# A change to a kernel

A Trainium2 kernel in raw Bass. Each change is traced through the code before it is run; then its result is given, and at the end why.

## The inputs

The reference program's inputs, by name, type and shape:

~~~text
x: float32 [8, 512, 256]
ctx_1024: float32 [8, 512, 256]
mask_Bx1xSxS2_ik1: int32 [8, 1, 512, 512]
L0_attn_ln_w: float32 [256]
L0_attn_ln_b: float32 [256]
L0_attn_in_proj_w: float32 [1288, 256]
L0_attn_conv_w: float32 [768, 4]
L0_attn_conv_b: float32 [768]
L0_attn_dt_bias: float32 [8]
L0_attn_A_log: float32 [8]
L0_attn_D: float32 [8]
L0_attn_norm_w: float32 [512]
L0_attn_out_proj_w: float32 [256, 512]
L0_xattn_adj: float32 [512, 512]
L0_xattn_Wq: float32 [256, 256]
L0_xattn_bq: float32 [256]
L0_xattn_Wk: float32 [256, 256]
L0_xattn_bk: float32 [256]
L0_xattn_Wv: float32 [256, 256]
L0_xattn_bv: float32 [256]
L0_xattn_Wo: float32 [256, 256]
L0_xattn_bo: float32 [256]
L0_ffn_tile_sigs: float32 [8, 32]
L0_ffn_W: float32 [8, 256, 256]
L0_ffn_b: float32 [8, 256]
~~~

## The kernel

This version passes the check below. Parts that the changes do not touch are left out, as marked.

~~~python
from contextlib import ExitStack
import numpy as np
import concourse.bass as bass
from concourse import mybir
F32 = mybir.dt.float32
F32R = mybir.dt.float32r
I32 = mybir.dt.int32
U32 = mybir.dt.uint32
ALU = mybir.AluOpType
ACT = mybir.ActivationFunctionType
AX = mybir.AxisListType
P = 128
B, S, E = 8, 512, 256
C = S // P
KE = E // P
DI, DS, NH, HD, DC = 512, 128, 8, 64, 4
KI = DI // P
CT = (DI + 2 * DS) // P
AH, AD = 16, 16
HG = 4
G = AH // HG
VW = 32
UNITS = C * AH
GROUPS = C * G
HP = AH // 2
PRE = 3
RING = 4
LAG = 3
PV = HG + LAG
OUT = AH + LAG
EVAC_DVE = (1, 5, 7, 11, 15)
NT = 8
PD = 32
EPS = 1e-5
MASKED = -1e30
SEG = 32
SEGS = S // SEG + NT
BLOCKS = SEGS * SEG // P
PAIRS = BLOCKS * B // 2
BUFS = 5
ROW = B * E
RT = dict(slot=P, first=NT, seg_at=S // SEG, seg=SEGS, before=NT * NT, block_at=BLOCKS - 1, blk=BLOCKS, blk_slot=BLOCKS, pos1=C)
CONV_ORDER = (4, 5, 0, 1, 2, 3)
ROUTE_B = B - 2
ONCE = {"cwb": 0, "prep": 0, "rload": ROUTE_B, "r0": ROUTE_B, "r1": ROUTE_B, "r2": ROUTE_B, "r3": ROUTE_B}
def conv_split(b):
    return ((4, 1), (5, 0, 2, 3)) if b == 0 else ((4, 0, 2, 3), (5, 1))
TICKS = 20
STAGES = {
# ... lines 50 to 88 left out
FIRST = {
# ... lines 90 to 130 left out
LEAD = 96
SLOTS = LEAD + B * UNITS + 16
# ... lines 133 to 149 left out
WHEN = schedule()
M_BANKS = 2
S_BANKS = 3
M_TILES = {}
# ... lines 154 to 163 left out
def build(nc, t):
    ctx = ExitStack()
    with ctx:
        def sb(name, shape, dt=F32):
            return ctx.enter_context(nc.sbuf_tensor(name, shape, dt))
        def sem(name):
            return ctx.enter_context(nc.semaphore(name))
        q_d = nc.dram_tensor("q_d", (B, C, 2, E, P), F32, kind="Internal").ap()
        k_d = nc.dram_tensor("k_d", (B, 2, E, S), F32, kind="Internal").ap()
        x2_d = nc.dram_tensor("x2_d", (S, ROW), F32, kind="Internal").ap()
# ... lines 174 to 179 left out
        wz = sb("wz", [P, KE, DI])
        wdt = sb("wdt", [P, KE, NH])
        wout = sb("wout", [P, KI, E])
        wq, wk, wv, wo = (sb(n, [P, KE, E]) for n in ("wq", "wk", "wv", "wo"))
        lnw, lnb = sb("lnw", [P, KE]), sb("lnb", [P, KE])
        cw, cb = sb("cw", [P, CT, DC]), sb("cb", [P, CT])
        dtb, nega = sb("dtb", [P, C, NH]), sb("nega", [P, NH])
        alog = sb("alog", [P, NH])
        dsk = sb("dsk", [P, NH])
        nw = sb("nw", [P, KI])
        bq, bk = sb("bq", [P, KE]), sb("bk", [P, KE])
        bvb, bob = sb("bvb", [P, E]), sb("bob", [P, E])
        x_in = sb("x_in", [P, C, E])
        ctx_in = sb("ctx_in", [P, KE, S])
        st, mv, ve, rs = sb("st", [P, C, 6]), sb("mv", [P, C, 2]), sb("ve", [P, C, 2]), sb("rs", [P, C, 2])
        xnr = sb("xnr", [P, 2, C, E])
        xn, xr = xnr[:, 0, :, :], xnr[:, 1, :, :]
        x1, xq = sb("x1", [P, C, E]), xr
        xnT = sb("xnT", [P, KE, S])
        pre = sb("pre", [P, PRE, DC - 1 + S])
        xc = sb("xc", [P, CT, S])
        th, sq = sb("th", [P, 2, S]), sb("sq", [P, DI])
        zt, zs = sb("zt", [P, 2, DI]), sb("zs", [P, DI])
        dts = sb("dts", [P, 8, C, NH])
        dt, dA = sb("dt", [P, C, NH]), sb("dA", [P, C, NH])
        ecum = sb("ecum", [P, 2, C, NH])
        L = sb("L", [P, NH, P])
# ... lines 207 to 212 left out
        ygT = sb("ygT", [P, KI, P])
        tap = ygT
        state = sb("state", [P, NH, HD])
        sdec = state
        ss, se, rr = sb("ss", [P, 1]), sb("se", [P, 1]), sb("rr", [P, 1])
        st2, mv2, ve2, r2 = sb("st2", [P, 6]), sb("mv2", [P, 2]), sb("ve2", [P, 1]), sb("r2", [P, 1])
        kf = zt
        kp = sb("kp", [P, 2, KE, S], F32R)
        xqT, qf = sb("xqT", [P, KE, P]), sb("qf", [P, KE, P])
        qp = sb("qp", [P, 2, KE, P], F32R)
        vas = [sb(f"va_{i}", [P, C, AH, VW]) for i in range(2)]
        ams = [sb(f"am_{i}", [P, C, S]) for i in range(2)]
        q_st = sb("q_st", [P, 2, HP, P], F32R)
        k_st = sb("k_st", [P, HP, S], F32R)
        T = sb("T", [P, RING, S])
        nmx = sb("nmx", [P, RING])
        PT = sb("PT", [P, 2, HG, C, P])
        OTs = sb("OTs", [P, S])
        rden = sb("rden", [P, AH])
        On = sb("On", [P, 2, AH, AD])
        OnT = sb("OnT", [P, KE, P])
        row_of, expert_of = sb("row_of", [P, BLOCKS], I32), sb("expert_of", [P, BLOCKS], I32)
        seg_expert = sb("seg_expert", [1, SEGS], I32)
        flat = PT[:, :, :, :, :].rearrange("p o h k i -> p (o h k i)")
        rt = kp[:, :, :, :].rearrange("p o k s -> p (o k s)").bitcast(F32)[:, 528:528 + sum(RT.values())]
        w_f = flat[:, 0:KE * NT * E].rearrange("p (k t e) -> p k t e", k=KE, t=NT)
        x_f = [kp[:, :, :, :].rearrange("p o k s -> p (o k s)").bitcast(F32), xnr[:, :, :, :].rearrange("p o c e -> p (o c e)"),
               xc[:, :, :].rearrange("p c s -> p (c s)")[:, 0:ROW], vas[1][:, :, :, :].rearrange("p c h v -> p (c h v)"),
               T[:, :, :].rearrange("p r s -> p (r s)")]
        seg_w = [ap[:, :, :].rearrange("p c s -> p (c s)").rearrange("p (j k e) -> p j k e", j=P // SEG, k=KE) for ap in ams]
        b_f = vas[0][:, :, :, :].rearrange("p c h v -> p (c h v)")[:, 0:BLOCKS * E].rearrange("p (k e) -> p k e", e=E)
        n_f, t_f = zt, xnT
        small = ti[:, :, :].rearrange("p h d -> p (h d)").rearrange("p (b n) -> p b n", b=2)
        st_f, mv_f = small[:, :, 0:6 * B], small[:, :, 6 * B:8 * B]
        ve_f, r_f = small[:, :, 8 * B:9 * B], small[:, :, 9 * B:10 * B]
        pm = [ctx.enter_context(nc.psum_tensor(f"pm{i}", [P, 512], F32)) for i in range(M_BANKS)]
        ps = [ctx.enter_context(nc.psum_tensor(f"ps{i}", [P, 512], F32)) for i in range(S_BANKS)]
        pt = [ctx.enter_context(nc.psum_tensor(f"pt{i}", [P, 512], F32)) for i in range(2)]
        po = ctx.enter_context(nc.psum_tensor("po", [P, 512], F32))
        ident_in, ln_in, w_in, consts, kv_in, more_consts = (sem(n) for n in ("ident_in", "ln_in", "w_in", "consts", "kv_in", "more_consts"))
        m_full = [sem(f"m_full{k}") for k in range(M_BANKS)]
        m_read = [sem(f"m_read{k}") for k in range(M_BANKS)]
        setup = {n: sem(f"setup_{n}") for n in ("act", "dve", "pool", "scaled")}
        PER = dict(
            x_loaded=16, ctx_loaded=16, mask_loaded0=16, mask_loaded1=16, stats=C, mean_var=C, var_eps=2, rstd=1, normed=C, ln_x=C, residual=1,
            conv_pool=0, tap_product=0, conv_dve=0, tanh=CT, silu=CT, z_tanh=C, dt_step=12, dt_exp=1, dt_series=2, dt_ready=4, gram_masked=C, decay_mask=2 * C, L=2 * C,
            weights=C, x_dt=C, x_decayed=C - 1, x_D=C, y_inter=C - 1, y_gated=C, sumsq=C, meansq=C, gate_rstd=C, state_decayed=C - 2,
            stats2=C, mean_var2=C, var_eps2=C, rstd2=C, query_normed=C, x1_bias=C, k_high=2, k_low=2, q_biased=C, q_high=C, q_low=C,
            v_half=2, mask_bias=C, score_bias=16, k_out=16 * 4, q_out=16 * 4 * C,
            k_in0=16 * 8, k_in1=16 * 8, k_in2=16 * 8, k_in3=16 * 8, q_in0=16 * 16, q_in1=16 * 16, score=UNITS, row_max=UNITS, probs=UNITS, turned=UNITS, evac_act=C * (AH - len(EVAC_DVE)), evac_dve=C * len(EVAC_DVE),
            pv=GROUPS, sums_out=C, sums_turned=C, recip=C, heads_normed=C,
            x2_out0=16 * 2, x2_out1=16 * 2)
        sems = {n: sem(n) for n in PER}
        def at(name, b, k):
            return max(b * PER[name] + k, 0)
        def tile(name, b):
            return M_TILES.get((name, b), 0)
        def bank(name, b):
            return pm[tile(name, b) % M_BANKS]
        def full(name, b):
            return m_full[tile(name, b) % M_BANKS]
        def read(name, b):
            return m_read[tile(name, b) % M_BANKS]
        def latest(names, b):
            return max((n for n in names if (n, b) in M_TILES), key=lambda n: M_TILES[n, b], default=names[0])
        def full_at(name, b):
            return tile(name, b) // M_BANKS + 1 if b >= 0 else 0
        def read_at(name, b):
            return full_at(name, b)
        def free_at(name, b):
            return tile(name, b) // M_BANKS
# ... lines 284 to 295 left out
        LEFT, RIGHT, OH, ST = 0, 800, 960, 1000
        def column(ap, n):
            return ap[:, :], t[n].rearrange("(k p) -> p k", p=P)
        def matrix(ap, n):
            return ap[:, :, :], t[n].rearrange("(k p) n -> p k n", p=P)
        def row(ap, n):
            return ap, t[n].partition_broadcast(P)
# ... lines 303 to 310 left out
        def total(which):
            return 16 * sum(1 for _, s_ in sp_loads + act_loads + kv_loads + more_loads if s_ is which)
        def unit(u):
            return u // AH, u % AH
        def evac_by(u):
            return "evac_dve" if u % AH in EVAC_DVE else "evac_act"
        def evac_at(u):
            return u // AH * (len(EVAC_DVE) if u % AH in EVAC_DVE else AH - len(EVAC_DVE)) + sum(1 for w in range(u % AH + 1) if (w in EVAC_DVE) == (u % AH in EVAC_DVE))
        def mt_order(mt):
            return CONV_ORDER.index(mt)
        def conv_by(mt, b):
            return "conv_pool" if mt in conv_split(b)[0] else "conv_dve"
        def conv_nth(mt, b):
            e = mt not in conv_split(b)[0]
            return sum(len(conv_split(i)[e]) for i in range(b)) + conv_split(b)[e].index(mt)
        def taps_at(mt, b, taps):
            return DC * conv_nth(mt, b) + taps if b >= 0 else 0
        with nc.allow_non_contiguous_dma("vectors of weights, once"), nc.Block() as block:
            @block.sync
            def _(sp):
                def load_x(b):
                    sp.dma_start(x_in[:, :, :], t["x"][b * S:(b + 1) * S, :].rearrange("(c p) e -> p c e", p=P)).then_inc(sems["x_loaded"], 16)
                def load_ctx(b):
                    sp.dma_start(ctx_in[:, :, :], t["ctxT"][b * E:(b + 1) * E, :].rearrange("(k p) s -> p k s", p=P)).then_inc(sems["ctx_loaded"], 16)
                def load_mask(b):
                    sp.dma_start(ams[b % 2][:, :, :].bitcast(I32), t["mask"][b * S:(b + 1) * S, :].rearrange("(c p) s -> p c s", p=P)).then_inc(sems[f"mask_loaded{b % 2}"], 16)
                def k_in(b, g):
                    for r, hl in enumerate((0, 1, 0, 1)):
                        src = k_d[b, hl, g * HG * AD:(g + 1) * HG * AD, :].rearrange("(n h d) s -> h d n s", h=2, d=AD)
                        for h in range(2):
                            sp.dma_start(k_st[(4 * h + r) * AD:(4 * h + r + 1) * AD, HG // 2 * g:HG // 2 * (g + 1), :].bitcast(F32),
                                         src[h]).then_inc(sems[f"k_in{g}"], 16)
                def q_in(b, c):
                    for r, hl in enumerate((0, 0, 1, 1)):
                        src = q_d[b, c, hl].rearrange("(n h d) s -> h d n s", h=2, d=AD)
                        for h in range(2):
                            sp.dma_start(q_st[(4 * h + r) * AD:(4 * h + r + 1) * AD, c % 2, :, :].bitcast(F32), src[h]).then_inc(sems[f"q_in{c % 2}"], 16)
                load_x(0)
                for (dst, src), loaded in sp_loads:
                    sp.dma_start(dst, src).then_inc(loaded, 16)
                load_ctx(0)
                for (dst, src), loaded in kv_loads + more_loads:
                    sp.dma_start(dst, src).then_inc(loaded, 16)
                load_mask(0)
                load_mask(1)
                def m(stg, b):
                    k = stg[0]
                    if k == "ln2r" and b + 1 < B:
                        sp.wait_ge(sems["normed"], at("normed", b, C))
                        sp.wait_ge(sems["residual"], at("residual", b, 1))
                        load_x(b + 1)
                    if k == "rload":
                        sp.wait_ge(sems["k_out"], at("k_out", b, 16 * 4))
                        sp.dma_start(pos_e, t["pe"]).then_inc(route_loads, 16)
                        sp.dma_start(sig_e, t["sigs"]).then_inc(route_loads, 16)
                        sp.dma_start(rt, t["rt"]).then_inc(route_loads, 16)
                    if k == "mask" and b >= 2:
                        sp.wait_ge(sems["row_max"], at("row_max", b - 1, 0))
                        load_mask(b)
                    if k == "ksplit":
                        sp.wait_ge(sems["k_low"], at("k_low", b, 2))
                        sp.wait_ge(sems["k_high"], at("k_high", b, 2))
                        for hl in range(2):
                            for kt in range(KE):
                                sp.dma_start(k_d[b, hl, kt * P:(kt + 1) * P, :], kp[:, hl, kt, :].bitcast(F32)).then_inc(sems["k_out"], 16)
                    if stg == ("v", 1) and b + 1 < B:
                        last = latest([("k", 0), ("k", 1), ("v", 0), ("v", 1)], b)
                        sp.wait_ge(full(last, b), full_at(last, b))
                        load_ctx(b + 1)
                    if k == "qsplit":
                        c = stg[1]
                        sp.wait_ge(sems["q_low"], at("q_low", b, c + 1))
                        sp.wait_ge(sems["q_high"], at("q_high", b, c + 1))
                        for hl in range(2):
                            for kt in range(KE):
                                sp.dma_start(q_d[b, c, hl, kt * P:(kt + 1) * P, :], qp[:, hl, kt, :].bitcast(F32)).then_inc(sems["q_out"], 16)
                    if k == "kin":
                        g = stg[1]
                        sp.wait_ge(sems["k_out"], at("k_out", b, 16 * 4))
                        sp.wait_ge(sems["score"], at("score", b, -AH + HG * (g + 1)))
                        k_in(b, g)
                    if k == "qin":
                        c = stg[1]
                        sp.wait_ge(sems["q_out"], at("q_out", b, 16 * 4 * (c + 1)))
                        sp.wait_ge(sems["score"], at("score", b, AH * (c - 1)))
                        q_in(b, c)
                    if k == "op":
                        q = stg[1]
                        sp.wait_ge(read(stg, b), read_at(stg, b))
                        sp.dma_start(x2_d[q * P:(q + 1) * P, b * E:(b + 1) * E], x1[:, q, :]).then_inc(sems[f"x2_out{q % 2}"], 16)
                for s_ in range(SLOTS):
                    for stg, b in WHEN["sp"][s_]:
                        m(stg, b)
                sp.wait_ge(sems["pv"], at("pv", B, 0))
                sp.dma_start(w_f, t["w_f"].rearrange("(k p) t e -> p k t e", p=P)).then_inc(step["f_w"], 16)
                for i in range(BUFS):
                    sp.wait_ge(f_out[i], 16 * len(range(i, BLOCKS, BUFS)))
            @block.tensor
            def _(pe):
                def mm(out, lhsT, rhs, first, last):
                    return pe.matmul(out, lhsT, rhs, start=first, stop=last)
                def m(stg, b):
# ... lines 413 to 417 left out
                    if b == 0 and k == "cum":
                        pe.wait_ge(consts, total(consts))
                        pe.wait_ge(setup["dve"], 2)
                    if b == 0 and k in ("k", "v"):
                        pe.wait_ge(kv_in, total(kv_in))
                    if b == 0 and k == "z":
                        pe.wait_ge(more_consts, total(more_consts))
                    if b == 0 and k in ("seg", "x1", "q2"):
                        pe.wait_ge(setup["scaled"], 2 + KI)
                    if k == "lnT":
                        pe.wait_ge(sems["normed"], at("normed", b, C))
# ... lines 429 to 455 left out
                    if k == "cum":
                        pe.wait_ge(read(("cum",), b), free_at(("cum",), b))
                        pe.wait_ge(sems["dt_ready"], at("dt_ready", b, 4))
                        mm(bank(("cum",), b)[:, 0:C * NH], triu[:, :], dA[:, :, :].rearrange("p c h -> p (c h)"), True, True)
                        mm(bank(("cum",), b)[:, C * NH:2 * C * NH], ones[:, :], dA[:, :, :].rearrange("p c h -> p (c h)"), True, True).then_inc(full(("cum",), b), 1)
                    if k == "k":
                        pe.wait_ge(sems["ctx_loaded"], at("ctx_loaded", b, 16))
# ... lines 463 to 482 left out
                    if k == "gx":
# ... lines 484 to 487 left out
                        mm(bank(("gb", c), b)[:, 0:P], xc[:, 4, cs], xc[:, 5, cs], True, True)
                        pe.transpose(bank(("gb", c), b)[:, P:2 * P], xc[:, 4, cs], ident[:, :]).then_inc(full(("gb", c), b), 1)
                        pe.wait_ge(read(("xt", c), b), free_at(("xt", c), b))
                        for kt in range(KI):
                            ins = pe.transpose(bank(("xt", c), b)[:, kt * P:(kt + 1) * P], xc[:, kt, cs], ident[:, :])
                        ins.then_inc(full(("xt", c), b), 1)
                    if k == "inter":
                        c = stg[1]
                        if c:
                            pe.wait_ge(read(("inter", c), b), free_at(("inter", c), b))
                            pe.wait_ge(read(("state", c - 1), b), read_at(("state", c - 1), b))
                            mm(bank(("inter", c), b)[:, :], xc[:, 5, c * P:(c + 1) * P], state[:, :, :].rearrange("p h d -> p (h d)"), True, True).then_inc(full(("inter", c), b), 1)
                    if k == "intra":
                        c = stg[1]
# ... lines 502 to 507 left out
                    if k == "state":
                        c = stg[1]
                        if c < C - 1:
                            pe.wait_ge(read(("state", c), b), free_at(("state", c), b))
                            pe.wait_ge(sems["x_decayed"], at("x_decayed", b, c + 1))
                            pe.wait_ge(read(("gb", c), b), read_at(("gb", c), b))
                            mm(bank(("state", c), b)[:, :], Bt[:, :], xw[:, :, :].rearrange("p h d -> p (h d)"), True, True).then_inc(full(("state", c), b), 1)
                    if k == "o":
                        c = stg[1]
# ... lines 517 to 572 left out
                    if k == "op":
                        q = stg[1]
                        pe.wait_ge(read(stg, b), free_at(stg, b))
                        pe.wait_ge(read(("ot", q), b), read_at(("ot", q), b))
                        for kt in range(KE):
                            ins = mm(bank(stg, b)[:, 0:E], OnT[:, kt, :], wo[:, kt, :], kt == 0, kt == KE - 1)
                        ins.then_inc(full(stg, b), 1)
                def score(a, u):
                    qt, h = unit(u)
                    if h == 0:
                        pe.wait_ge(sems[f"q_in{qt % 2}"], at(f"q_in{qt % 2}", a, 16 * 8 * (qt // 2 + 1)))
                    if qt == 0 and h % HG == 0:
                        pe.wait_ge(sems[f"k_in{h // HG}"], at(f"k_in{h // HG}", a, 16 * 8))
                    pe.wait_ge(sems["row_max"], at("row_max", a, u + 1 - S_BANKS))
                    half = slice(h % 2 * P // 2, (h % 2 + 1) * P // 2)
                    pe.matmul(ps[(a * UNITS + u) % S_BANKS][:, :], q_st[half, qt % 2, h // 2, :], k_st[half, h // 2, :], start=True, stop=True,
                              tile_position=(h % 2 * P // 2, 0)).then_inc(sems["score"], 1)
                def turn(a, u):
                    pe.wait_ge(sems["probs"], at("probs", a, u + 1))
                    pe.wait_ge(sems[evac_by(u - 2)], at(evac_by(u - 2), a, evac_at(u - 2)))
                    for kt in range(C):
                        ins = pe.transpose(pt[u % 2][:, kt * P:(kt + 1) * P], T[:, u % RING, kt * P:(kt + 1) * P], ident[:, :])
                    ins.then_inc(sems["turned"], 1)
                def pv(a, n):
                    g = n % G
                    if n == 0:
                        pe.wait_ge(sems["v_half"], at("v_half", a, 2))
                        for j in range(2):
                            pe.wait_ge(read(("v", j), a), read_at(("v", j), a))
                    for u in range(HG * n, HG * (n + 1)):
                        if u == HG * (n + 1) - 1 or evac_by(u) != evac_by(HG * (n + 1) - 1):
                            pe.wait_ge(sems[evac_by(u)], at(evac_by(u), a, evac_at(u)))
                    if g == 0:
                        pe.wait_ge(sems["heads_normed"], at("heads_normed", a, n // G))
                    for kt in range(C):
                        for hh in range(HG):
                            ins = pe.matmul(po[VW * hh:VW * (hh + 1), g * P:(g + 1) * P], vas[a % 2][:, kt, g * HG + hh, :], PT[:, n % 2, hh, kt, :],
                                            start=(kt == 0), stop=(kt == C - 1), tile_position=(0, VW * hh), skip_group_check=True)
                    ins.then_inc(sems["pv"], 1)
                def turn_out(a, qt):
                    pe.wait_ge(sems["sums_out"], at("sums_out", a, qt + 1))
                    for g in range(G):
                        ins = pe.transpose(po[:, g * P:(g + 1) * P], OTs[:, g * P:(g + 1) * P], ident[:, :])
                    ins.then_inc(sems["sums_turned"], 1)
                for s_ in range(SLOTS):
                    a, u = divmod(s_ - LEAD, UNITS)
                    if 0 <= a < B and u % 2 == 0:
                        score(a, u)
                        score(a, u + 1)
                    a, v = divmod(s_ - LEAD - LAG, UNITS)
                    if 0 <= a < B:
                        turn(a, v)
                    a, v = divmod(s_ - LEAD - PV, UNITS)
                    if 0 <= a < B and v % HG == 0:
                        pv(a, v // HG)
# ... lines 628 to 653 left out
            def _(act):
                for (dst, src), loaded in act_loads:
                    act.dma_start(dst, src).then_inc(loaded, 16)
                def m(stg, b):
                    k = stg[0]
                    if b == 0 and k == "lnT":
                        act.wait_ge(ln_in, total(ln_in))
                    if b == 0 and k == "bc":
                        act.wait_ge(setup["dve"], 3)
                    if b == 0 and k == "k":
                        act.wait_ge(kv_in, total(kv_in))
                    if b == 0 and k == "q2":
                        act.wait_ge(setup["scaled"], 2 + KI)
                    if k == "lnT":
                        last = latest([("bc", i) for i in range(CT)] + [("z", c) for c in range(C)], b - 1)
# ... lines 669 to 672 left out
                    if k == "dt1":
                        act.wait_ge(sems["dt_step"], at("dt_step", b, 2))
                        act.activation(dts[:, 2, :, :], dts[:, 1, :, :], ACT.Exp, scale=-1.0).then_inc(sems["dt_exp"], 1)
                        if b == 0:
                            act.wait_ge(consts, total(consts))
                            act.activation(nega[:, :], alog[:, :], ACT.Exp).then_inc(setup["act"], 1)
                            act.wait_ge(setup["act"], 1)
                            act.mul(nega[:, :], nega[:, :], -1.0).then_inc(setup["act"], 1)
                    if k == "bc":
                        act.wait_ge(full(stg, b), full_at(stg, b))
                        i = mt_order(stg[1])
                        was, of = CONV_ORDER[i - PRE], b if i >= PRE else b - 1
                        if of >= 0:
                            act.wait_ge(sems[conv_by(was, of)], taps_at(was, of, DC))
                        act.copy(pre[:, i % PRE, DC - 1:], bank(stg, b)[:, :]).then_inc(read(stg, b), 1)
                    if k == "z":
                        act.wait_ge(full(stg, b), full_at(stg, b))
# ... lines 690 to 723 left out
                    if k == "gate":
                        c = stg[1]
                        if b == 0 and c == 0:
                            act.wait_ge(setup["scaled"], 2 + KI)
                        act.wait_ge(sems["meansq"], at("meansq", b, c))
                        act.wait_ge(sems["y_gated"], at("y_gated", b, c + 1))
# ... lines 730 to 746 left out
                    if k == "q2":
                        c = stg[1]
                        act.wait_ge(full(("q", c), b), full_at(("q", c), b))
                        act.wait_ge(sems["q_low"], at("q_low", b, c))
                        act.activation(qf[:, 0, :], bank(("q", c), b)[:, 0:P], ACT.Identity, bias=bq[:, 0:1], scale=AD ** -0.5).then_inc(sems["q_biased"], 1)
                        act.activation(qf[:, 1, :], bank(("q", c), b)[:, P:2 * P], ACT.Identity, bias=bq[:, 1:2], scale=AD ** -0.5).then_inc(read(("q", c), b), 1)
                    if k == "r0":
                        act.wait_ge(route_loads, 16 * 3)
# ... lines 755 to 763 left out
                def silu(b, mt):
                    act.wait_ge(sems[conv_by(mt, b)], taps_at(mt, b, DC))
                    act.wait_ge(sems["silu"], at("silu", b, mt_order(mt) - 1))
                    act.activation(th[:, mt_order(mt) % 2, :], xc[:, mt, :], ACT.Tanh).then_inc(sems["tanh"], 1)
                def evac(a, v):
                    n = v // HG
                    act.wait_ge(sems["turned"], at("turned", a, v + 1))
                    act.wait_ge(sems["pv"], at("pv", a, n - 1))
                    act.copy(PT[:, n % 2, v % HG, :, :].rearrange("p k i -> p (k i)"), pt[v % 2][:, :]).then_inc(sems["evac_act"], 1)
                def take_sums(a, qt):
                    act.wait_ge(sems["pv"], at("pv", a, G * (qt + 1)))
                    act.wait_ge(sems["sums_turned"], at("sums_turned", a, qt))
                    act.copy(OTs[:, :], po[:, :]).then_inc(sems["sums_out"], 1)
                def exp(a, u):
                    act.wait_ge(sems["row_max"], at("row_max", a, u + 1))
                    act.activation(T[:, u % RING, :], T[:, u % RING, :], ACT.Exp, bias=nmx[:, u % RING:u % RING + 1], scale=-1.0).then_inc(sems["probs"], 1)
# ... lines 780 to 791 left out
                def place(k):
                    act.wait_ge(step["f_product"], B // 2 * max(0, k - 1))
                    for j in range(P // SEG):
                        expert = act.value_load(seg_expert[0:1, P // SEG * k + j:P // SEG * k + j + 1], min_val=0, max_val=NT - 1)
                        act.copy(seg_w[k % 2][:, j, :, :], w_f[:, :, bass.ds(expert, 1), :].rearrange("p k o e -> p k (o e)")).then_inc(step["f_placed"], 1)
# ... lines 797 to 807 left out
            def route(dve, stg, b):
                def then(ins):
                    ins.then_inc(step["f_routed"], 1)
                    routed[0] += 1
                    dve.wait_ge(step["f_routed"], routed[0])
                def view(at_, *shape):
                    n = int(np.prod(shape))
                    ap = tmp[:, at_:at_ + n]
                    return ap.rearrange("p (a b) -> p a b", b=shape[-1]) if len(shape) == 2 else ap
                def over(ap, shape, axis):
                    letters = {1: "p (o a) -> p o a", 2: "p (a o) -> p a o"}[axis]
                    return ap.rearrange(letters, o=1).broadcast_to(shape)
# ... lines 820 to 834 left out
                if stg[0] == "r2":
# ... lines 836 to 840 left out
                    then(dve.tensor_tensor(before, over(segs, [P, NT, NT], 1), rcol["before"].rearrange("p (a b) -> p a b", b=NT), ALU.mult))
# ... lines 842 to 855 left out
                    then(dve.tensor_tensor(right, over(rcol["blk"], [P, C, BLOCKS], 1), over(block, [P, C, BLOCKS], 2), ALU.is_equal))
                    dve.tensor_tensor(right, right, over(rcol["pos1"], [P, C, BLOCKS], 2), ALU.mult).then_inc(step["f_tables"], 1)
                    seg_n, slot_n = view(ST + 280, SEGS, NT), view(ST + 480, BLOCKS, NT)
                    seg_f, slot_f = view(ST + 540, SEGS), view(ST + 570, BLOCKS)
# ... lines 860 to 862 left out
                    then(dve.tensor_copy(seg_expert[0:1, :], seg_f[0:1, :]))
                    then(dve.tensor_tensor(slot_n, over(ends, [P, BLOCKS, NT], 1), over(rcol["blk_slot"], [P, BLOCKS, NT], 2), ALU.is_le))
                    then(dve.tensor_reduce(slot_f, slot_n, AX.X, ALU.add))
                    then(dve.tensor_scalar(slot_f, slot_f, float(NT - 1), None, ALU.min))
                    then(dve.tensor_copy(expert_of[:, :], slot_f))
                if stg[0] == "r3":
                    held, empty = view(ST + 580, BLOCKS), view(ST + 590, BLOCKS)
                    then(dve.tensor_scalar(empty, product[:, 0:BLOCKS], 0.0, 1e6, ALU.is_equal, ALU.mult))
                    dve.scalar_tensor_tensor(held, product[:, 0:BLOCKS], -1.0, empty, ALU.add, ALU.add).then_inc(read(stg, b), 1)
                    dve.wait_ge(read(stg, b), read_at(stg, b))
                    dve.tensor_copy(row_of[:, :], held).then_inc(step["f_rows"], 1)
            @block.vector
            def _(dve):
                dve.memset(nhalf[:, :], -0.5).then_inc(setup["dve"], 1)
                dve.memset(ones[:, :], 1.0).then_inc(setup["dve"], 1)
                dve.memset(pre[:, :, 0:DC - 1], 0.0).then_inc(setup["dve"], 1)
                def m(stg, b):
                    k = stg[0]
                    if k == "cwb":
                        dve.wait_ge(consts, total(consts))
                        dve.tensor_scalar(cw[:, :, :], cw[:, :, :], 0.5, None, ALU.mult).then_inc(setup["dve"], 1)
                        dve.tensor_scalar(cb[:, :], cb[:, :], 0.5, None, ALU.mult).then_inc(setup["dve"], 1)
                    if k == "prep":
                        dve.wait_ge(more_consts, total(more_consts))
                        dve.tensor_scalar(bq[:, :], bq[:, :], AD ** -0.5, None, ALU.mult).then_inc(setup["scaled"], 1)
                        dve.tensor_copy(stril[:, :], sq[:, 0:P]).then_inc(setup["scaled"], 1)
                        for kt in range(KI):
                            dve.tensor_scalar(wout[:, kt, :], wout[:, kt, :], nw[:, kt:kt + 1], 0.5, ALU.mult, ALU.mult).then_inc(setup["scaled"], 1)
                    if k in ("r1", "r2", "r3"):
                        route(dve, stg, b)
                    if b == 0 and k == "v":
                        dve.wait_ge(kv_in, total(kv_in))
                        dve.wait_ge(setup["pool"], 4)
                    if b == 0 and k == "dt1":
                        dve.wait_ge(consts, total(consts))
                    if b == 0 and stg == ("dt2", 3):
                        dve.wait_ge(setup["act"], 2)
                    if b == 0 and k == "conv":
                        dve.wait_ge(setup["dve"], 5)
                    if k == "ln1":
                        dve.wait_ge(sems["x_loaded"], at("x_loaded", b, 16))
                        for c in range(C):
                            dve.bn_stats(st[:, c, :], x_in[:, c, :]).then_inc(sems["stats"], 1)
                        dve.wait_ge(sems["ln_x"], at("ln_x", b, 0))
                        for c in range(C):
# ... lines 908 to 912 left out
                    if k == "ln2":
# ... lines 914 to 916 left out
                        for c in range(C):
                            dve.tensor_scalar(xn[:, c, :], x_in[:, c, :], mv[:, c, 0:1], rs[:, c, 1:2], ALU.subtract, ALU.mult).then_inc(sems["normed"], 1)
                    if k == "ln2r":
                        if b:
                            dve.wait_ge(full(("xqT", C - 1), b - 1), full_at(("xqT", C - 1), b - 1))
                        for c in range(C):
                            dve.tensor_scalar(xr[:, c, :], x_in[:, c, :], mv[:, c, 0:1], rs[:, c, 0:1], ALU.subtract, ALU.mult).then_inc(sems["ln_x"], 1)
                    if k == "dt1":
                        dve.wait_ge(sems["dt_ready"], at("dt_ready", b, 0))
# ... lines 926 to 929 left out
                        def step(ins):
                            ins.then_inc(sems["dt_step"], 1)
# ... lines 932 to 972 left out
                    if k == "v":
                        j = stg[1]
                        dve.wait_ge(full(("v", j), b), full_at(("v", j), b))
                        if j == 0:
                            dve.wait_ge(sems["pv"], at("pv", b - 1, 0))
                        for i in range(2):
                            ins = dve.tensor_tensor(vas[b % 2][:, 2 * j + i, :, 0:AD], bank(("v", j), b)[:, i * E:(i + 1) * E].rearrange("p (h d) -> p h d", d=AD),
# ... lines 980 to 1018 left out
                    if k == "intra":
# ... lines 1020 to 1025 left out
                        src = ti if c else xD
                        dve.tensor_tensor(ti[:, :, :], v3(bank(("intra", c), b)[:, :]), src[:, :, :], ALU.add).then_inc(read(("intra", c), b), 1)
                    if k == "state":
                        if c < C - 1:
# ... lines 1030 to 1095 left out
                def conv(b, mt):
                    src = pre[:, mt_order(mt) % PRE, :]
                    last = latest([("gb", C - 1), ("xt", C - 1), ("inter", C - 1)], b - 1)
                    dve.wait_ge(full(last, b - 1), full_at(last, b - 1))
                    dve.wait_ge(read(("bc", mt), b), read_at(("bc", mt), b))
                    dve.tensor_scalar(xc[:, mt, :], src[:, 0:S], cw[:, mt, 0:1], cb[:, mt:mt + 1], ALU.mult, ALU.add).then_inc(sems["conv_dve"], 1)
                    for j in range(1, DC):
                        dve.wait_ge(sems["conv_dve"], taps_at(mt, b, j))
                        dve.scalar_tensor_tensor(xc[:, mt, :], src[:, j:j + S], cw[:, mt, j:j + 1], xc[:, mt, :], ALU.mult, ALU.add).then_inc(sems["conv_dve"], 1)
                def silu(b, mt):
                    i = mt_order(mt)
                    dve.wait_ge(sems["tanh"], at("tanh", b, i + 1))
                    dve.scalar_tensor_tensor(xc[:, mt, :], th[:, i % 2, :], 1.0, xc[:, mt, :], ALU.add, ALU.mult).then_inc(sems["silu"], 1)
                def take_max(a, u):
                    qt, h = unit(u)
                    if u == 0:
                        dve.wait_ge(sems["score_bias"], at("score_bias", a, 16))
                    dve.wait_ge(sems["turned"], at("turned", a, u + 1 - RING))
                    dve.wait_ge(sems["score"], at("score", a, u + 1))
                    dve.tensor_tensor_reduce(T[:, u % RING, :], ps[(a * UNITS + u) % S_BANKS][:, :], ams[a % 2][:, qt, :], -1.0, 3e38, ALU.add, ALU.min, nmx[:, u % RING:u % RING + 1]).then_inc(sems["row_max"], 1)
                def evac(a, v):
                    n = v // HG
                    dve.wait_ge(sems["turned"], at("turned", a, v + 1))
                    dve.wait_ge(sems["pv"], at("pv", a, n - 1))
                    dve.tensor_copy(PT[:, n % 2, v % HG, :, :].rearrange("p k i -> p (k i)"), pt[v % 2][:, :]).then_inc(sems["evac_dve"], 1)
                def norm_heads(a, qt):
                    dve.wait_ge(sems["sums_turned"], at("sums_turned", a, qt + 1))
                    if qt >= 2:
                        dve.wait_ge(full(("ot", qt - 2), a), full_at(("ot", qt - 2), a))
                    else:
                        dve.wait_ge(full(("ot", qt + 2), a - 1), full_at(("ot", qt + 2), a - 1))
                    po3 = po[:, :].rearrange("p (h v) -> p h v", h=AH)
                    dve.reciprocal(rden[:, :], po3[:, :, AD]).then_inc(sems["recip"], 1)
                    dve.wait_ge(sems["recip"], at("recip", a, qt + 1))
                    dve.tensor_tensor(On[:, qt % 2, :, :], po3[:, :, 0:AD], rden[:, :].rearrange("p (h o) -> p h o", o=1).broadcast_to([P, AH, AD]),
                                      ALU.mult).then_inc(sems["heads_normed"], 1)
# ... lines 1132 to 1143 left out
                def stats(k, rows):
                    if rows[0] == 0:
                        dve.wait_ge(f_in[k % BUFS], 16 * (k // BUFS + 1))
                        dve.wait_ge(step["f_normed"], B * max(0, k - 1))
                    for j in rows:
                        dve.bn_stats(st_f[:, k % 2, 6 * j:6 * (j + 1)], x_f[k % BUFS][:, j * E:(j + 1) * E]).then_inc(step["f_stats"], 1)
                    for j in rows:
                        dve.wait_ge(step["f_stats"], B * k + j + 1)
                        dve.bn_aggr(mv_f[:, k % 2, 2 * j:2 * j + 2], st_f[:, k % 2, 6 * j:6 * (j + 1)]).then_inc(step["f_mean_var"], 1)
                    if rows[-1] == B - 1:
                        dve.wait_ge(step["f_mean_var"], B * (k + 1))
                        dve.tensor_scalar(ve_f[:, k % 2, :].rearrange("p (j o) -> p j o", o=1), mv_f[:, k % 2, :].rearrange("p (j o) -> p j o", o=2)[:, :, 1:2], EPS, None, ALU.add).then_inc(step["f_var_eps"], 1)
                stats(0, range(B))
                for m_ in range(PAIRS + 2):
                    k, n = m_ // (B // 2), m_ % (B // 2)
                    if m_ < PAIRS:
                        dve.wait_ge(step["f_rstd"], k + 1)
                        dve.wait_ge(step["f_turned"], max(0, m_ - 1))
                        for j in (2 * n, 2 * n + 1):
                            dve.tensor_scalar(n_f[:, m_ % 2, j % 2 * E:(j % 2 + 1) * E], x_f[k % BUFS][:, j * E:(j + 1) * E], mv_f[:, k % 2, 2 * j:2 * j + 1], r_f[:, k % 2, j:j + 1],
                                              ALU.subtract, ALU.mult).then_inc(step["f_normed"], 1)
                        if k + 1 < BLOCKS:
                            stats(k + 1, (2 * n, 2 * n + 1))
                    if m_ >= 2:
                        w = m_ - 2
                        dve.wait_ge(step["f_biased"], w + 1)
                        dve.wait_ge(step["f_product"], w + 1)
                        two = x_f[w // (B // 2) % BUFS][:, w % (B // 2) * 2 * E:(w % (B // 2) + 1) * 2 * E]
                        dve.tensor_tensor(two, ps[w % 2][:, :], two, ALU.add).then_inc(step["f_sum"], 1)
            @block.gpsimd
            def _(pool):
                for i in range(2):
                    pool.memset(vas[i][:, :, :, :], 0.0).then_inc(setup["pool"], 1)
                    pool.wait_ge(setup["pool"], 2 * i + 1)
                    pool.memset(vas[i][:, :, :, AD:AD + 1], 1.0).then_inc(setup["pool"], 1)
                def conv(b, mt):
                    src, n = pre[:, mt_order(mt) % PRE, :], conv_nth(mt, b)
                    if b == 0:
                        pool.wait_ge(setup["dve"], 5)
                    last = latest([("gb", C - 1), ("xt", C - 1), ("inter", C - 1)], b - 1)
                    pool.wait_ge(full(last, b - 1), full_at(last, b - 1))
                    pool.wait_ge(full(("out", C - 1), b - 1), full_at(("out", C - 1), b - 1))
                    pool.wait_ge(read(("bc", mt), b), read_at(("bc", mt), b))
                    pool.tensor_scalar(xc[:, mt, :], src[:, 0:S], cw[:, mt, 0:1], cb[:, mt:mt + 1], ALU.mult, ALU.add).then_inc(sems["conv_pool"], 1)
                    for j in range(1, DC):
                        pool.wait_ge(sems["conv_pool"], DC * n + j if j > 1 else DC * n)
                        pool.tensor_scalar(tap[:, :, :].rearrange("p k i -> p (k i)"), src[:, j:j + S], cw[:, mt, j:j + 1], 0.0, ALU.mult, ALU.add).then_inc(sems["tap_product"], 1)
                        pool.wait_ge(sems["conv_pool"], DC * n + j)
                        pool.wait_ge(sems["tap_product"], (DC - 1) * n + j)
                        pool.tensor_tensor(xc[:, mt, :], xc[:, mt, :], tap[:, :, :].rearrange("p k i -> p (k i)"), ALU.add).then_inc(sems["conv_pool"], 1)
                def m(stg, b):
                    k = stg[0]
# ... lines 1196 to 1200 left out
                    if k == "ln2r":
                        pool.wait_ge(sems["ln_x"], at("ln_x", b, C))
                        pool.tensor_tensor(xr[:, :, :], x_in[:, :, :], xr[:, :, :], ALU.add).then_inc(sems["residual"], 1)
                    if k == "conv":
                        conv(b, stg[1])
# ... lines 1206 to 1256 left out
                        pool.tensor_tensor(r2[:, :], ve2[:, :], nhalf[:, 0:1], ALU.pow).then_inc(sems["rstd2"], 1)
                    if k == "xq":
                        c = stg[1]
                        pool.wait_ge(sems["query_normed"], at("query_normed", b, c + 1))
                        pool.tensor_tensor(x1[:, c, :], x1[:, c, :], bob[:, :], ALU.add).then_inc(sems["x1_bias"], 1)
                for s_ in range(SLOTS):
                    for stg, b in WHEN["pool"][s_]:
                        m(stg, b)
                def gather(k):
                    pool.indirect_dma_start(x_f[k % BUFS], None, x2_d, bass.IndirectOffsetOnAxis(row_of[:, k:k + 1].bitcast(U32), 0),
                                            bounds_check=S - 1, oob_is_err=False).then_inc(f_in[k % BUFS], 16)
                pool.wait_ge(step["f_rows"], 1)
                pool.wait_ge(sems["pv"], at("pv", B - 1, 0))
                for k in range(BLOCKS):
                    pool.indirect_dma_start(b_f[:, k, :], None, t["b_f"], bass.IndirectOffsetOnAxis(expert_of[:, k:k + 1].bitcast(U32), 0),
                                            bounds_check=NT - 1, oob_is_err=False).then_inc(step["f_b"], 16)
                pool.wait_ge(sems["x2_out0"], at("x2_out0", B, 0))
                pool.wait_ge(sems["x2_out1"], at("x2_out1", B, 0))
                for k in range(BUFS):
                    gather(k)
                pool.wait_ge(step["f_b"], 16 * BLOCKS)
                def rstd(k):
                    pool.wait_ge(step["f_var_eps"], k + 1)
                    pool.tensor_tensor(r_f[:, k % 2, :], ve_f[:, k % 2, :], nhalf[:, 0:B], ALU.pow).then_inc(step["f_rstd"], 1)
                def scatter(k):
                    pool.wait_ge(step["f_sum"], B // 2 * (k + 1))
                    pool.indirect_dma_start(t["out"], bass.IndirectOffsetOnAxis(row_of[:, k:k + 1].bitcast(U32), 0), x_f[k % BUFS], None,
                                            bounds_check=S - 1, oob_is_err=False).then_inc(f_out[k % BUFS], 16)
                rstd(0)
                for m_ in range(PAIRS):
                    k, n = m_ // (B // 2), m_ % (B // 2)
                    pool.wait_ge(step["f_normed"], 2 * (m_ + 1))
                    rows = x_f[k % BUFS][:, 2 * n * E:2 * (n + 1) * E].rearrange("p (b e) -> p b e", e=E)
                    pool.tensor_tensor(rows, rows, b_f[:, k, :].rearrange("p (o e) -> p o e", o=1).broadcast_to([P, 2, E]), ALU.add).then_inc(step["f_biased"], 1)
                    if n == 1 and k:
                        scatter(k - 1)
# ... lines 1293 to 1299 left out
def _positions():
    div = np.exp(np.arange(0, PD, 2, dtype=np.float32) * np.float32(-np.log(10000.0) / PD))
    ang = np.arange(S, dtype=np.float32)[:, None] * div
    pe = np.zeros((S, PD), np.float32)
    pe[:, 0::2], pe[:, 1::2] = np.sin(ang), np.cos(ang)
    return pe
def _route_table():
    p, t_ = np.arange(P), np.arange(NT)
    rows = dict(slot=np.arange(P), first=NT - t_, seg_at=SEG * np.arange(S // SEG), seg=np.arange(SEGS), before=(t_[None, :] < t_[:, None]).reshape(-1),
                block_at=P * np.arange(1, BLOCKS), blk=np.arange(BLOCKS), blk_slot=(P * np.arange(BLOCKS)[None, :] + p[:, None]) // SEG,
                pos1=P * np.arange(C)[None, :] + p[:, None] + 1)
    return np.concatenate([np.broadcast_to(rows[k], (P, w)) for k, w in RT.items()], 1).astype(np.float32)
def _arrays(x, ctx_1024, mask_Bx1xSxS2_ik1, **w):
    def lay(a):
        return np.ascontiguousarray(np.asarray(a))
# ... lines 1315 to 1330 left out
def kernel(**inputs):
    import concourse.bacc as bacc
    from concourse.bass_utils import run_bass_kernel_spmd
    nc = bacc.Bacc("TRN2", target_bir_lowering=False, num_devices=1)
    arrays = {f"in_{k}": v for k, v in _arrays(**inputs).items()}
    t = {k[3:]: nc.dram_tensor(k, v.shape, mybir.dt.from_np(v.dtype), kind="ExternalInput").ap() for k, v in arrays.items()}
    t["out"] = nc.dram_tensor("out", (S, ROW), F32, kind="ExternalOutput").ap()
    build(nc, t)
    r = run_bass_kernel_spmd(nc, [arrays], core_ids=[0])
    return np.ascontiguousarray(r.results[0]["out"].reshape(S, B, E).transpose(1, 0, 2))
~~~

## The check

Each version is built for the chip and then run in the instruction-level simulator with its race detector on. The run must end, and the outputs must be finite and agree with the reference within bounds. A version can fail by a data race, a semaphore race, a deadlock, NaN or inf, wrong values, a read of memory that it has not written, or a refusal by the build. The simulator fills memory that was never written with NaN and refuses most reads of bytes that still belong to an earlier tile.

## Change 1, to the kernel above

~~~diff
--- before.py
+++ after.py
@@ -19,7 +19,8 @@
 AH, AD = 16, 16
 HG = 4
 G = AH // HG
-VW = 32
+VW = 17
+VT = 32
 UNITS = C * AH
 GROUPS = C * G
 HP = AH // 2
@@ -189,8 +190,9 @@
         nw = sb("nw", [P, KI])
         bq, bk = sb("bq", [P, KE]), sb("bk", [P, KE])
         bvb, bob = sb("bvb", [P, E]), sb("bob", [P, E])
-        x_in = sb("x_in", [P, C, E])
-        ctx_in = sb("ctx_in", [P, KE, S])
+        xio = sb("xio", [P, 2, C * E])
+        x_in = xio[:, 0, :].rearrange("p (c e) -> p c e", c=C)
+        ctx_in = xio[:, 1, :].rearrange("p (k s) -> p k s", k=KE)
         st, mv, ve, rs = sb("st", [P, C, 6]), sb("mv", [P, C, 2]), sb("ve", [P, C, 2]), sb("rs", [P, C, 2])
         xnr = sb("xnr", [P, 2, C, E])
         xn, xr = xnr[:, 0, :, :], xnr[:, 1, :, :]
@@ -222,7 +224,7 @@
         qp = sb("qp", [P, 2, KE, P], F32R)
         vas = [sb(f"va_{i}", [P, C, AH, VW]) for i in range(2)]
         ams = [sb(f"am_{i}", [P, C, S]) for i in range(2)]
-        q_st = sb("q_st", [P, 2, HP, P], F32R)
+        q_st = sb("q_st", [P, 2, AH, P], F32R)
         k_st = sb("k_st", [P, HP, S], F32R)
         T = sb("T", [P, RING, S])
         nmx = sb("nmx", [P, RING])
@@ -237,10 +239,10 @@
         rt = kp[:, :, :, :].rearrange("p o k s -> p (o k s)").bitcast(F32)[:, 528:528 + sum(RT.values())]
         w_f = flat[:, 0:KE * NT * E].rearrange("p (k t e) -> p k t e", k=KE, t=NT)
         x_f = [kp[:, :, :, :].rearrange("p o k s -> p (o k s)").bitcast(F32), xnr[:, :, :, :].rearrange("p o c e -> p (o c e)"),
-               xc[:, :, :].rearrange("p c s -> p (c s)")[:, 0:ROW], vas[1][:, :, :, :].rearrange("p c h v -> p (c h v)"),
+               xc[:, :, :].rearrange("p c s -> p (c s)")[:, 0:ROW], xio[:, :, :].rearrange("p i n -> p (i n)"),
                T[:, :, :].rearrange("p r s -> p (r s)")]
         seg_w = [ap[:, :, :].rearrange("p c s -> p (c s)").rearrange("p (j k e) -> p j k e", j=P // SEG, k=KE) for ap in ams]
-        b_f = vas[0][:, :, :, :].rearrange("p c h v -> p (c h v)")[:, 0:BLOCKS * E].rearrange("p (k e) -> p k e", e=E)
+        b_f = pre[:, :, :].rearrange("p n s -> p (n s)")[:, 0:BLOCKS * E].rearrange("p (k e) -> p k e", e=E)
         n_f, t_f = zt, xnT
         small = ti[:, :, :].rearrange("p h d -> p (h d)").rearrange("p (b n) -> p b n", b=2)
         st_f, mv_f = small[:, :, 0:6 * B], small[:, :, 6 * B:8 * B]
@@ -252,7 +254,7 @@
         ident_in, ln_in, w_in, consts, kv_in, more_consts = (sem(n) for n in ("ident_in", "ln_in", "w_in", "consts", "kv_in", "more_consts"))
         m_full = [sem(f"m_full{k}") for k in range(M_BANKS)]
         m_read = [sem(f"m_read{k}") for k in range(M_BANKS)]
-        setup = {n: sem(f"setup_{n}") for n in ("act", "dve", "pool", "scaled")}
+        setup = {n: sem(f"setup_{n}") for n in ("act", "dve", "pool", "scaled", "zeros", "sums")}
         PER = dict(
             x_loaded=16, ctx_loaded=16, mask_loaded0=16, mask_loaded1=16, stats=C, mean_var=C, var_eps=2, rstd=1, normed=C, ln_x=C, residual=1,
             conv_pool=0, tap_product=0, conv_dve=0, tanh=CT, silu=CT, z_tanh=C, dt_step=12, dt_exp=1, dt_series=2, dt_ready=4, gram_masked=C, decay_mask=2 * C, L=2 * C,
@@ -344,7 +346,7 @@
                     for r, hl in enumerate((0, 0, 1, 1)):
                         src = q_d[b, c, hl].rearrange("(n h d) s -> h d n s", h=2, d=AD)
                         for h in range(2):
-                            sp.dma_start(q_st[(4 * h + r) * AD:(4 * h + r + 1) * AD, c % 2, :, :].bitcast(F32), src[h]).then_inc(sems[f"q_in{c % 2}"], 16)
+                            sp.dma_start(q_st[(4 * h + r) * AD:(4 * h + r + 1) * AD, c % 2, :, :].rearrange("p (n h) i -> p h n i", h=2)[:, h, :, :].bitcast(F32), src[h]).then_inc(sems[f"q_in{c % 2}"], 16)
                 load_x(0)
                 for (dst, src), loaded in sp_loads:
                     sp.dma_start(dst, src).then_inc(loaded, 16)
@@ -584,9 +586,9 @@
                     if qt == 0 and h % HG == 0:
                         pe.wait_ge(sems[f"k_in{h // HG}"], at(f"k_in{h // HG}", a, 16 * 8))
                     pe.wait_ge(sems["row_max"], at("row_max", a, u + 1 - S_BANKS))
-                    half = slice(h % 2 * P // 2, (h % 2 + 1) * P // 2)
-                    pe.matmul(ps[(a * UNITS + u) % S_BANKS][:, :], q_st[half, qt % 2, h // 2, :], k_st[half, h // 2, :], start=True, stop=True,
-                              tile_position=(h % 2 * P // 2, 0)).then_inc(sems["score"], 1)
+                    if a == 0 and u == 0:
+                        pe.wait_ge(setup["zeros"], 4)
+                    mm(ps[(a * UNITS + u) % S_BANKS][:, :], q_st[:, qt % 2, h, :], k_st[:, h // 2, :], True, True).then_inc(sems["score"], 1)
                 def turn(a, u):
                     pe.wait_ge(sems["probs"], at("probs", a, u + 1))
                     pe.wait_ge(sems[evac_by(u - 2)], at(evac_by(u - 2), a, evac_at(u - 2)))
@@ -595,6 +597,8 @@
                     ins.then_inc(sems["turned"], 1)
                 def pv(a, n):
                     g = n % G
+                    if a == 0 and n == 0:
+                        pe.wait_ge(setup["sums"], 1)
                     if n == 0:
                         pe.wait_ge(sems["v_half"], at("v_half", a, 2))
                         for j in range(2):
@@ -606,8 +610,8 @@
                         pe.wait_ge(sems["heads_normed"], at("heads_normed", a, n // G))
                     for kt in range(C):
                         for hh in range(HG):
-                            ins = pe.matmul(po[VW * hh:VW * (hh + 1), g * P:(g + 1) * P], vas[a % 2][:, kt, g * HG + hh, :], PT[:, n % 2, hh, kt, :],
-                                            start=(kt == 0), stop=(kt == C - 1), tile_position=(0, VW * hh), skip_group_check=True)
+                            ins = pe.matmul(po[VT * hh:VT * hh + VW, g * P:(g + 1) * P], vas[a % 2][:, kt, g * HG + hh, :], PT[:, n % 2, hh, kt, :],
+                                            start=(kt == 0), stop=(kt == C - 1), tile_position=(0, VT * hh), skip_group_check=True)
                     ins.then_inc(sems["pv"], 1)
                 def turn_out(a, qt):
                     pe.wait_ge(sems["sums_out"], at("sums_out", a, qt + 1))
@@ -876,6 +880,7 @@
                 dve.memset(nhalf[:, :], -0.5).then_inc(setup["dve"], 1)
                 dve.memset(ones[:, :], 1.0).then_inc(setup["dve"], 1)
                 dve.memset(pre[:, :, 0:DC - 1], 0.0).then_inc(setup["dve"], 1)
+                dve.memset(po[:, :], 0.0).then_inc(setup["sums"], 1)
                 def m(stg, b):
                     k = stg[0]
                     if k == "cwb":
@@ -1176,6 +1181,9 @@
                     pool.memset(vas[i][:, :, :, :], 0.0).then_inc(setup["pool"], 1)
                     pool.wait_ge(setup["pool"], 2 * i + 1)
                     pool.memset(vas[i][:, :, :, AD:AD + 1], 1.0).then_inc(setup["pool"], 1)
+                for i in range(2):
+                    for h in range(2):
+                        pool.memset(q_st[(1 - h) * P // 2:(2 - h) * P // 2, i, :, :].rearrange("p (n h) q -> p h n q", h=2)[:, h, :, :], 0.0).then_inc(setup["zeros"], 1)
                 def conv(b, mt):
                     src, n = pre[:, mt_order(mt) % PRE, :], conv_nth(mt, b)
                     if b == 0:
@@ -1266,7 +1274,8 @@
                     pool.indirect_dma_start(x_f[k % BUFS], None, x2_d, bass.IndirectOffsetOnAxis(row_of[:, k:k + 1].bitcast(U32), 0),
                                             bounds_check=S - 1, oob_is_err=False).then_inc(f_in[k % BUFS], 16)
                 pool.wait_ge(step["f_rows"], 1)
-                pool.wait_ge(sems["pv"], at("pv", B - 1, 0))
+                pool.wait_ge(sems["conv_dve"], DC * sum(len(conv_split(b)[1]) for b in range(B)))
+                pool.wait_ge(sems["conv_pool"], DC * sum(len(conv_split(b)[0]) for b in range(B)))
                 for k in range(BLOCKS):
                     pool.indirect_dma_start(b_f[:, k, :], None, t["b_f"], bass.IndirectOffsetOnAxis(expert_of[:, k:k + 1].bitcast(U32), 0),
                                             bounds_check=NT - 1, oob_is_err=False).then_inc(step["f_b"], 16)
~~~

### Trace

1. The hunks in order.
 - `VW` goes from 32 to 17, and `VT = 32` is new.
 - `x_in` and `ctx_in` become views of `xio` `[P, 2, 1024]`.
 - `q_st` goes from `[P,2,8,128]` to `[P,2,16,128]`. `vas` narrows through `VW`.
 - `x_f[3]` moves from `vas[1]` to `xio`, and `b_f` from `vas[0]` to `pre`.
 - Two semaphores are added, `setup["zeros"]` and `setup["sums"]`.
 - `q_in` writes only heads of parity `h` on half `h`.
 - `score` becomes one K=128 matmul with a wait for `zeros` 4.
 - `pv` waits for `sums` 1 and writes `po[VT*hh:VT*hh+VW]`.
 - Vector gets a memset of `po`. Pool gets four memsets of `q_st`.
 - Pool's tail wait on `pv` is replaced by waits on `conv_dve` and `conv_pool`.

2. Shapes and space. `vas` goes from 4·16·32·4 = 8192 B to 4·16·17·4 = 4352 B, twice, which saves 7680 B. `q_st` grows from 8192 to 16384 B. The net is +512 B per partition. The whole total cannot be formed because some allocations are left out. `xio` equals the two former tensors, 4096 B each. Its `(c e)` split is 4·256 and its `(k s)` split is 2·512, both 1024. `x_f[3]` has 2·1024 = 2048 = `ROW` columns. SEGS = 24 and BLOCKS = 6, so `b_f` needs 1536 columns, and `pre` has 3·515 = 1545. All views fit.

3. Where does `q_in` put each head? The source `"(n h d) s -> h d n s"` makes the head 2n+h. The destination `"p (n h) i -> p h n i"` indexed at `h` selects slot 2n+h on partitions (4h+r)·16. For h=1, r=3 that is partitions 112..127, slots 1,3,..15. `score` for head 5 reads `q_st[:, qt % 2, 5, :]` and `k_st[:, 2, :]`: the data is on partitions 64..127, and `k_st` holds head 5 there. This matches.

4. Who writes the other half? The memset for h=0 covers partitions 64:128 of even slots, and for h=1 partitions 0:64 of odd slots, for both values of `i`. With the DMAs, every byte of `q_st` is written. The four increments meet `pe.wait_ge(setup["zeros"], 4)` before the first score. Later `q_in` calls touch only the data positions, so the zeros survive to batch 7. The first DMA and the memsets touch disjoint bytes.

5. The full-height matmul also reads the partner head's rows of `k_st`. Could those be unwritten or being reloaded? `k_in(b, g)` issues 4·2 = 8 DMAs covering both halves for n = 2g, 2g+1, and PE waits for 16·8 at `h % HG == 0`. Head 4 needs n=2, which is in g=1. Head 7 needs n=3, also in g=1. For the reload, `at("score", b, -AH + HG * (g + 1))` for g=0 is 64b-12, which is past heads 0..3 of the last query tile. No other head reads n=0,1, so the widened read stays inside the guarded group. The added terms are 0 times finite values.

6. Reload of `q_st`: `q_in(b, c)` waits for `score` at 64b+16(c-1). For c=2 that is 64b+16, all heads of tile 0 in the same half-buffer. For c=0 of batch b it is 64b-16, tile 2 of the previous batch finished. The guard holds with sixteen slots.

7. Legality of the `q_st` memset. It is a Pool write into SBUF, starting at partition 0 or 64 with 64 partitions and free dims 8 by 128. The dtype is F32R, since the view is not bitcast. The value is zero, identical in either float form. The Trainium skill does not say whether a memset may carry this dtype; this remains a modest risk of a refusal. The score matmul itself is 128×128 by 128×512 into one 2 KiB bank.

8. The `pv` output. For hh=3 it covers partitions 96..112, with 17 stationary columns at column tile 96. The Trainium skill says the column tile follows the output's start partition at 0/32/64/96, and 17 rows stay inside one quadrant. The first matmul has `start=(kt == 0)`, and its zero region is that quadrant of the bank. Earlier groups g in the bank are complete by then, and each hh has its own quadrant, so the kt=1..3 adds land correctly. That the bits cover 32 partitions does not matter, because rows 17..31 are never a `pv` target.

9. What do rows 17..31 of each quadrant hold when `act.copy(OTs[:, :], po[:, :])` reads them? At qt=0 of batch 0 they are zeros from `dve.memset(po[:, :], 0.0)`, a legal fp32 PSUM write. PE waits for `sums` 1 before its first `pv`, and ACT waits for `pv`, so the memset is ordered before both. No two engines share the bank at that time. A `first_mm` clears bits and not data, so the zeros remain readable.

10. After `turn_out` the gap partitions hold transposed numbers for queries 17..31 and so on. At qt=1 those finite values are copied and transposed into columns 32·j+17..31. `norm_heads` reads `po3[:, :, 0:AD]` and `po3[:, :, AD]`, where v = 512/16 = 32, so only columns 0..16 of each head are read. Repeated copies do not grow the values. The next `pv` waits for `heads_normed` at g=0. This also closes the first-read question for tiles 1..3.

11. `vas` with width 17: the memset covers everything, then `AD:AD+1` is column 16, the last one, and is set to one. The V write uses `0:AD`. The `pool` count remains 4, because the new memsets use another semaphore.

12. `b_f` on `pre`: are all convolution reads done? Each convolution increments DC = 4 times on either engine. Vector has 4 + 7·2 = 18, giving 72. Pool has 2 + 7·4 = 30, giving 120. The waits use `[1]` for Vector and `[0]` for Pool, as `conv_by` does. Pool's last add waits for `tap_product`, so the tap's read of `pre` is covered too. Each convolution waits for `read(("bc", mt), b)`, so the ACT writes precede it. Reaching 72 and 120 requires every convolution of batch 7, after which no printed line writes `pre`.

13. The removed `pv` wait protected `vas[0]`, which is no longer overwritten. Does anything else lean on it? `expert_of` is written in `r2`, before `f_rows`. The `x_f` gathers still wait for `x2_out0` and `x2_out1` at B, that is 256 each, all 32 stores. `w_f` has its own wait on the sync queue.

14. `x_f[3]` on `xio`: the stores of batch 7 follow `op`, then the heads, then `pv`, which needs K and V, so the `ctx_in` reads are over. The `x_in` reads feed the normalisation and `residual` that the same batch consumes. `load_x(b + 1)` and `load_ctx(b + 1)` stop at `b + 1 < B`. The gather is ordered after all of them. Padding rows skipped by the bounds check keep finite x or context values, and their scatter is skipped too.

15. Progress: the new memsets wait for nothing new, the new PE waits are met by those start-up instructions, and Pool's convolution waits come after its own slot loop, while Vector's convolutions need no tail work of Pool. No cycle forms.

16. Weighing: the riskiest new access is ACT's read of the gap rows of `po`, closed by `dve.memset(po[:, :], 0.0).then_inc(setup["sums"], 1)` and PE's wait. Next is the full-height read of `k_st`, closed by the `k_in` wait of 16·8. The remaining doubt is the builder: the F32R memset, the 17-column tile and the 512 B growth. The forecast is a pass.

Verdict before the run: it passes the check (chance of passing: 80 in 100).

### Result

The version was refused by the build.

~~~text
AssertionError: memset: ap has dtype dt.float32r, which MEMSET cannot write (the compiler back end fails NEFF generation with NCC_IXCG864, an ISA check); memset a float32 bitcast of the access pattern instead, ap.bitcast(dt.float32), which fills it with the constant's float32 bits (a float32r matmul truncates the low 12 mantissa bits of whatever the tile holds)
  line 1347, in kernel: build(nc, t)
  line 1178, in build: @block.gpsimd
  line 1186, in _: pool.memset(q_st[(1 - h) * P // 2:(2 - h) * P // 2, i, :, :].rearrange("p (n h) q -> p h n q", h=2)[:, h, :, :], 0.0).then_inc(setup["zeros"], 1)
~~~

## Trying a fix

Step 7 named this risk. The message's dt.float32r is the F32R of `q_st` `[P, 2, AH, P]`; its line 1186 is the new Pool memset, which takes that view without a bitcast. It needs a float32 view, as the `q_in` destination already has.

~~~diff
--- before.py
+++ after.py
@@ -1184,5 +1184,5 @@
                 for i in range(2):
                     for h in range(2):
-                        pool.memset(q_st[(1 - h) * P // 2:(2 - h) * P // 2, i, :, :].rearrange("p (n h) q -> p h n q", h=2)[:, h, :, :], 0.0).then_inc(setup["zeros"], 1)
+                        pool.memset(q_st[(1 - h) * P // 2:(2 - h) * P // 2, i, :, :].rearrange("p (n h) q -> p h n q", h=2)[:, h, :, :].bitcast(F32), 0.0).then_inc(setup["zeros"], 1)
                 def conv(b, mt):
                     src, n = pre[:, mt_order(mt) % PRE, :], conv_nth(mt, b)
~~~

The memset now writes float32 zeros over the same bytes, and the `q_in` destination uses the same rearrange, index and bitcast. The four increments of `setup["zeros"]` and the space stay unchanged. The other new memset, of `po`, is already F32. A fault that the refusal hid may still show: the 17-column tiles, or a left-out use of `pre` or `xio`. A pass is more likely than not. Chance of passing: 80 in 100.

The patched version failed with a data race.

~~~text
RaceCondition: Serialization hazard (Pool instruction with Q7 core 4 writing SBUF partitions 64-79 then Pool instruction with Q7 core 0 writing SBUF partitions 64-79): the earlier instruction is Pool instruction #8 and engine Pool is only synchronized with Pool instructions through #7 when the current instruction issues; two Q7 cores both reading, or both writing, the same 16 SBUF partitions at the same time can corrupt data and hang the Pool engine (seen on trn2 hardware). Make the Pool engine wait for the earlier instruction's completion before it issues the current one.
Earlier instruction:
I-20683 :  PL Memset wait:S[setup_pool]>=3 out=[dt.float32@va_1_set+16:[[1088, 128], [17, 64]]] mode=Const constant=1065353216  update:S[setup_pool]++1
Current instruction:
[cut]
~~~

### A second try, on top of the first

The first try's fault is gone: the build accepts the memset, and a race that the refusal hid now shows. The earlier instruction, I-20683, is the ones memset of `vas[1]`; it starts at partition 0, so Q7 core 4 writes 64-79. The current one is cut, but the first `q_st` memset (h=0), added by the change, fits: it starts at partition 64, so its core 0 writes 64-79. Pool has waited only for `setup["pool"]` 3, so the fourth memset, #8, may still run. The same slip recurs afterwards: the next full-height Pool instruction, in `ln1`, puts core 4 on the 64-79 of a `q_st` memset. The repair needs a completion wait on each side. Among themselves the four memsets give each core its own partitions.

~~~diff
--- before.py
+++ after.py
@@ -1182,7 +1182,9 @@
                     pool.wait_ge(setup["pool"], 2 * i + 1)
                     pool.memset(vas[i][:, :, :, AD:AD + 1], 1.0).then_inc(setup["pool"], 1)
+                pool.wait_ge(setup["pool"], 4)
                 for i in range(2):
                     for h in range(2):
                         pool.memset(q_st[(1 - h) * P // 2:(2 - h) * P // 2, i, :, :].rearrange("p (n h) q -> p h n q", h=2)[:, h, :, :].bitcast(F32), 0.0).then_inc(setup["zeros"], 1)
+                pool.wait_ge(setup["zeros"], 4)
                 def conv(b, mt):
                     src, n = pre[:, mt_order(mt) % PRE, :], conv_nth(mt, b)
~~~

Waiting for `setup["pool"]` 4 finishes all four `vas` memsets before a core takes partitions from a start of 64. Waiting for `setup["zeros"]` 4 finishes the `q_st` memsets before any later Pool instruction. Each count equals the increments issued by Pool just before it, so neither wait can block, and no semaphore gains an increment. A later race over `pre`, `xio` or the gap rows of `po` could still be hidden, yet the trace orders those accesses. Chance of passing: 80 in 100.

The patched version passed the check.

The two runs show that the refusal was hiding the race and that the bitcast with both waits passes; the patched version was not run on a chip. The patch cures both faults. Neither wait was tested alone, so the hazard after the memsets is read from the code. The waits are needed only while the memsets stay on Pool: on Vector, beside `dve.memset(po[:, :], 0.0)`, they would use no Q7 core.

## Why change 1 failed

The dtype rule comes from the message: a memset cannot write float32r, whatever constant it stores. Rearranging and indexing keep the dtype, and a bitcast changes it.

The runs showed a second fault. A Pool compute instruction counts its Q7 cores from the start partition of its operand, so a start of 64 hands a group of partitions to another core than a start of 0 does. The Trainium skill's GPSIMD page says that consecutive Pool instructions are no barrier between the cores. A wait on the earlier instruction's completion or an explicit drain is therefore needed where two cores could then both read, or both write, the same 16 partitions at once, unless an earlier wait already covers it. `pool.wait_ge(setup["zeros"], 4)` supplies it after the memsets, as the wait on `setup["pool"]` does before them.

Before the change, the printed memsets with a printed allocation filled F32 tensors, and the printed Pool compute instructions started at partition 0, so each core kept its own partitions and program order on that core was enough against this hazard.

On a chip. The build refuses this version, so no program exists and nothing reaches a chip.

The trace in hindsight. Step 7 went wrong twice. It saw that the dtype is F32R, then leaned on the value being "identical in either float form" and called the rest "a modest risk of a refusal". The stored bits were not the question; whether the instruction accepts the dtype was. The printed DMAs into `q_st` and `k_st` end in `.bitcast(F32)`, which was a hint, though no proof of a refusal.

The same step noted a start "at partition 0 or 64" and did not ask which Q7 core then serves which partitions. Step 15 says that "the new memsets wait for nothing new". That holds for progress, but the missing wait was the race. Step 4 checked the memsets against the DMAs and not against their neighbours on Pool. Step 16 is wrong to call the builder "The remaining doubt": the race between Pool instructions is no matter of the builder, and the step does not name it.

The recounts hold: 7680 B saved against 8192 B added, and 72 and 120 for the convolution waits. The other doubts in step 16, the 17-column tile and the 512 B growth, are unchanged in the patched version, which passed.

To carry over. When a change adds a memset on a buffer declared F32R, check the dtype of the final view, since the builder refuses a memset of a float32r view even for zero; a float32 bitcast of the view passes. When a change adds a Pool compute instruction of any dtype, compare its start partition with those of the Pool instructions before and after it, adjacent or not: where two Q7 cores could both read, or both write, the same 16 partitions at once, the later instruction must issue only after a wait or an explicit drain has shown that the earlier one is complete.
